# A change to a kernel

A Trainium2 kernel in Tile for eight cores. Each change is traced through the code before it is run; then its result is given, and at the end why.

## The kernel

This version passes the check below.

~~~python
from concourse import mybir
F32 = mybir.dt.float32
F16 = mybir.dt.float16
BF = mybir.dt.bfloat16
U32 = mybir.dt.uint32
I32 = mybir.dt.int32
ACTF = mybir.ActivationFunctionType
OP = mybir.AluOpType
AX = mybir.AxisListType
T, D, V, E, FF = 112, 256, 375, 8, 1024
NB, JB = 3, 16
VP, VJ = 125, 3
G = E + 1
EPS = 1e-5
ALL8 = ("core_a", "core_b", "hbm")
def input_shard_spec():
    return {
        "x": (ALL8, None, None),
        "ctx_1024": (ALL8, None, None),
        "L0_ffn_w1": (ALL8, None, None),
        "L0_ffn_b1": (ALL8, None),
        "L0_ffn_w2": (ALL8, None, None),
        "L0_ffn_b2": (ALL8, None),
    }
def kernel(tc, ins, outs):
    nc = tc.nc
    x_in, ctx_in = ins["x"], ins["ctx_1024"]
    gw_in = ins["L0_ffn_gate_w"]
    w1_in, b1_in, w2_in, b2_in = (ins["L0_ffn_" + n] for n in ("w1", "b1", "w2", "b2"))
    out = outs[0]
    pe, dve, act, pool = nc.tensor, nc.vector, nc.scalar, nc.gpsimd
    with (
        tc.sbuf_pool(name="sb", bufs=1) as sb,
        tc.psum_pool(name="psH", bufs=3) as psH,
        tc.psum_pool(name="psY", bufs=3) as psY,
        tc.psum_pool(name="psC", bufs=1) as psC,
    ):
        recv = sb.tile([128, E, 2, NB, JB], BF, name="recv")
        yr = [sb.tile([128, D], BF, name=f"yr{i}") for i in range(NB)]
        every = sb.tile([T, E, D], BF, name="every")
        shared = [recv[:], *[t[:] for t in yr], every[:]]
        def dummies(n, cols=512):
            d_ps = psY.tile([128, 512], F32, name="d_ps", tag="y")
            for _ in range(n):
                pe.matmul(d_ps[:, :cols], lhsT=zeros[:, :128], rhs=zeros[:, :cols], start=True, stop=True)
        with (
            tc.collective(replica_groups=[list(range(8))], shared_outs=shared, sems=NB + 2) as cc,
            tc.manual_schedule(),
        ):
            ctx = sb.tile([VP, VJ, D], BF, name="ctx")
            nc.sync.dma_start(out=ctx[:], in_=ctx_in[0].rearrange("(p j) d -> p j d", j=VJ))
            x_sb = sb.tile([T, D], BF, name="x_sb")
            pool.dma_start(out=x_sb[:], in_=x_in[0])
            gw = sb.tile([128, 2, E], BF, name="gw")
            nc.sync.dma_start(out=gw[:], in_=gw_in[:, :].rearrange("(k p) e -> p k e", p=128))
            b1r = sb.tile([8, 128], BF, name="b1r")
            nc.sync.dma_start(out=b1r[:], in_=b1_in[0].rearrange("(c p) -> c p", p=128))
            b2r = sb.tile([1, D], BF, name="b2r")
            nc.sync.dma_start(out=b2r[:], in_=b2_in[:, :])
            w1 = sb.tile([128, 2, FF], BF, name="w1")
            nc.sync.dma_start(out=w1[:], in_=w1_in[0].rearrange("(k p) f -> p k f", p=128))
            w2 = sb.tile([128, 8, D], BF, name="w2")
            nc.sync.dma_start(out=w2[:], in_=w2_in[0].rearrange("(c p) d -> p c d", p=128))
            zeros = sb.tile([128, 512], BF, name="zeros")
            dve.memset(zeros[:], 0.0)
            avg = sb.tile([128, 128], BF, name="avg")
            dve.memset(avg[:], 1.0 / D)
            ident = sb.tile([128, 128], BF, name="ident")
            pool.memset(ident[:], 1.0)
            pool.affine_select(out=ident[:], in_=ident[:], compare_op=OP.is_equal, fill=0.0,
                               base=0, pattern=[[-1, 128]], channel_multiplier=1)
            identh = sb.tile([128, 128], F16, name="identh")
            dve.tensor_copy(out=identh[:], in_=ident[:])
            mhalf = sb.tile([T, 1], F32, name="mhalf")
            dve.memset(mhalf[:], -0.5)
            ones_h = sb.tile([1, 128], F16, name="ones_h")
            dve.memset(ones_h[:], 1.0)
            ones_b = sb.tile([1, 128], BF, name="ones_b")
            dve.memset(ones_b[:], 1.0)
            gch = sb.tile([128, 2, G], F16, name="gch")
            dve.memset(gch[:], 1.0 / D)
            gcl = sb.tile([128, 2, G], F16, name="gcl")
            dve.memset(gcl[:], 0.0)
            utri = sb.tile([T, T], F16, name="utri")
            pool.memset(utri[:], 1.0)
            pool.affine_select(out=utri[:], in_=utri[:], compare_op=OP.is_ge, fill=0.0,
                               base=0, pattern=[[1, T]], channel_multiplier=-1)
            iota_e = sb.tile([T, E], U32, name="iota_e")
            pool.iota(iota_e[:], pattern=[[1, E]], base=0, channel_multiplier=0)
            base_e = sb.tile([1, E], F16, name="base_e")
            pool.iota(base_e[:], pattern=[[128, E]], base=0, channel_multiplier=0,
                      allow_small_or_imprecise_dtypes=True)
            dummies(3)
            st1 = sb.tile([T, 6], F32, name="st1")
            dve.bn_stats(out=st1[:], in_=x_sb[:])
            mv1 = sb.tile([T, 2], F32, name="mv1")
            dve.bn_aggr(out=mv1[:], in_=st1[:])
            xch = sb.tile([T, D], F16, name="xch")
            dve.tensor_scalar(out=xch[:], in0=x_sb[:], scalar1=mv1[:, 0:1], scalar2=None, op0=OP.subtract)
            xcl = sb.tile([T, D], F16, name="xcl")
            dve.scalar_tensor_tensor(out=xcl[:], in0=x_sb[:], scalar=mv1[:, 0:1], in1=xch[:],
                                     op0=OP.subtract, op1=OP.subtract)
            nmx1 = sb.tile([T, 1], F32, name="nmx1")
            rs1 = sb.tile([T, 1], F32, name="rs1")
            pool.tensor_scalar(out=rs1[:], in0=mv1[:, 1:2], scalar1=EPS, scalar2=None, op0=OP.add)
            pool.tensor_tensor(out=rs1[:], in0=rs1[:], in1=mhalf[:], op=OP.pow)
            nrs1 = sb.tile([T, 1], F32, name="nrs1")
            pool.tensor_scalar(out=nrs1[:], in0=rs1[:], scalar1=-1.0, scalar2=None, op0=OP.mult)
            pool.tensor_scalar(out=nmx1[:], in0=mv1[:, 0:1], scalar1=-1.0, scalar2=None, op0=OP.mult)
            iota_s = sb.tile([T, NB, E, JB], F16, name="iota_s")
            pool.iota(iota_s[:], pattern=[[JB, NB], [128, E], [1, JB]], base=1, channel_multiplier=0,
                      allow_small_or_imprecise_dtypes=True)
            ctxT = sb.tile([128, 2, VJ, VP], BF, name="ctxT")
            cps = []
            for k in range(2):
                c_ps = psH.tile([128, VJ, 128], BF, name="c_ps", tag="h")
                for j in range(VJ):
                    pe.transpose(c_ps[:, j, :VP], ctx[:, j, k * 128:(k + 1) * 128], ident[:VP, :VP])
                cps.append(c_ps)
            xh_ps = psC.tile([128, 2, T], F16, name="xh_ps", tag="c0")
            for k in range(2):
                pe.transpose(xh_ps[:, k, :], xch[:, k * 128:(k + 1) * 128], identh[:T, :T])
            xl_ps = psC.tile([128, 2, T], F16, name="xl_ps", tag="c1")
            for k in range(2):
                pe.transpose(xl_ps[:, k, :], xcl[:, k * 128:(k + 1) * 128], identh[:T, :T])
            dve.tensor_copy(out=ctxT[:, 0, :, :], in_=cps[0][:, :, :VP])
            act.copy(out=ctxT[:, 1, :, :], in_=cps[1][:, :, :VP])
            xhT = sb.tile([128, 2, T], F16, name="xhT")
            dve.tensor_copy(out=xhT[:], in_=xh_ps[:])
            xlT = sb.tile([128, 2, T], F16, name="xlT")
            dve.tensor_copy(out=xlT[:], in_=xl_ps[:])
            s_ps = psH.tile([T, VJ, VP], F32, name="s_ps", tag="h")
            for n, (lhs, k) in enumerate(((xhT, 0), (xlT, 0), (xhT, 1), (xlT, 1))):
                pe.matmul(s_ps[:], lhsT=lhs[:, k, :], rhs=ctxT[:, k, :, :], start=(n == 0), stop=(n == 3))
            gm_ps = psY.tile([128, E], F32, name="gm_ps", tag="y")
            for k in range(2):
                pe.matmul(gm_ps[:], lhsT=avg[:], rhs=gw[:, k, :], start=(k == 0), stop=(k == 1))
            gc = sb.tile([128, 2, E], F32, name="gc")
            dve.tensor_tensor(out=gc[:], in0=gw[:], in1=gm_ps[:, None, :].broadcast_to([128, 2, E]), op=OP.subtract)
            dve.tensor_copy(out=gch[:, :, :E], in_=gc[:])
            dve.tensor_tensor(out=gcl[:, :, :E], in0=gc[:], in1=gch[:, :, :E], op=OP.subtract)
            cg_ps = psY.tile([VP, VJ, G], F32, name="cg_ps", tag="y")
            for j in range(VJ):
                for n, (g, k) in enumerate(((gch, 0), (gch, 1), (gcl, 0), (gcl, 1))):
                    pe.matmul(cg_ps[:, j, :], lhsT=ctxT[:, k, j, :], rhs=g[:, k, :], start=(n == 0), stop=(n == 3))
            xg_ps = psY.tile([T, E], F32, name="xg_ps", tag="y")
            terms = [(a, g, k) for a, g in ((xhT, gch), (xhT, gcl), (xlT, gch)) for k in range(2)]
            for n, (a, g, k) in enumerate(terms):
                pe.matmul(xg_ps[:], lhsT=a[:, k, :], rhs=g[:, k, :E], start=(n == 0), stop=(n == 5))
            nmx = sb.tile([T, 1], F32, name="nmx")
            junk = sb.tile([T, VJ, VP], BF, name="junk")
            dve.tensor_scalar(out=junk[:], in0=s_ps[:], scalar1=nrs1[:], scalar2=3.0e38,
                              op0=OP.mult, op1=OP.min, accum_out=nmx[:])
            prob = sb.tile([T, VJ, VP], F16, name="prob")
            ssum = sb.tile([T, 1], F32, name="ssum")
            act.activation(out=prob[:], in_=s_ps[:], func=ACTF.Exp, bias=nmx[:], scale=rs1[:], accum_out=ssum[:])
            cgh = sb.tile([VP, VJ, G], F16, name="cgh")
            dve.tensor_copy(out=cgh[:], in_=cg_ps[:])
            cgl = sb.tile([VP, VJ, G], F16, name="cgl")
            dve.tensor_tensor(out=cgl[:], in0=cg_ps[:], in1=cgh[:], op=OP.subtract)
            xl = sb.tile([T, G], F32, name="xl")
            dve.memset(xl[:, E:G], 0.0)
            dve.tensor_copy(out=xl[:, :E], in_=xg_ps[:])
            pT_ps = psC.tile([VP, VJ, T], F16, name="pT_ps", tag="c0")
            for j in range(VJ):
                pe.transpose(pT_ps[:, j, :], prob[:, j, :], identh[:T, :T])
            rsum = sb.tile([T, 1], F32, name="rsum")
            dve.reciprocal(out=rsum[:], in_=ssum[:])
            dgh = sb.tile([T, T], F16, name="dgh")
            dve.tensor_scalar(out=dgh[:], in0=identh[:T, :T], scalar1=ssum[:], scalar2=None, op0=OP.mult)
            pT = sb.tile([VP, VJ, T], F16, name="pT")
            dve.tensor_copy(out=pT[:], in_=pT_ps[:])
            u_ps = psY.tile([T, D], F32, name="u_ps", tag="y")
            pe.matmul(u_ps[:], lhsT=dgh[:], rhs=x_sb[:], start=True, stop=False)
            for j in range(VJ):
                pe.matmul(u_ps[:], lhsT=pT[:, j, :], rhs=ctx[:, j, :], start=False, stop=(j == VJ - 1))
            lp_ps = psC.tile([T, G], F32, name="lp_ps", tag="c1")
            for n, (g, j) in enumerate([(g, j) for g in (cgh, cgl) for j in range(VJ)]):
                pe.matmul(lp_ps[:], lhsT=pT[:, j, :], rhs=g[:, j, :], start=(n == 0), stop=(n == 5))
            lg = sb.tile([T, G], F32, name="lg")
            dve.scalar_tensor_tensor(out=lg[:], in0=lp_ps[:], scalar=rsum[:], in1=xl[:], op0=OP.mult, op1=OP.add)
            mx8 = sb.tile([T, 8], F32, name="mx8")
            dve.max(out=mx8[:], in_=lg[:, :E])
            d2 = sb.tile([T, 1], F32, name="d2")
            dve.tensor_scalar(out=d2[:], in0=lg[:, E:G], scalar1=lg[:, E:G], scalar2=EPS,
                              op0=OP.mult, op1=OP.subtract)
            m2 = sb.tile([T, 1], F32, name="m2")
            dve.tensor_tensor(out=m2[:], in0=lg[:, E:G], in1=mv1[:, 0:1], op=OP.add)
            ix8 = sb.tile([T, 8], U32, name="ix8")
            dve.max_index(out=ix8[:], in_max=mx8[:], in_values=lg[:, :E])
            oneh = sb.tile([T, E], F16, name="oneh")
            dve.tensor_tensor(out=oneh[:], in0=iota_e[:], in1=ix8[:, 0:1].broadcast_to([T, E]), op=OP.is_equal)
            pos_ps = psC.tile([T, E], F32, name="pos_ps", tag="c1")
            pe.matmul(pos_ps[:], lhsT=ones_h[:, :T], rhs=base_e[:], start=True, stop=False)
            pe.matmul(pos_ps[:], lhsT=utri[:], rhs=oneh[:], start=False, stop=True)
            sq = sb.tile([T, D], F32, name="sq")
            vs2 = sb.tile([T, 1], F32, name="vs2")
            act.activation(out=sq[:], in_=u_ps[:], func=ACTF.Square, bias=nmx1[:], scale=rsum[:], accum_out=vs2[:])
            v2 = sb.tile([T, 1], F32, name="v2")
            dve.tensor_scalar(out=v2[:], in0=vs2[:], scalar1=1.0 / D, scalar2=d2[:], op0=OP.mult, op1=OP.subtract)
            rs2 = sb.tile([T, 1], F32, name="rs2")
            pool.tensor_tensor(out=rs2[:], in0=v2[:], in1=mhalf[:], op=OP.pow)
            xc2 = sb.tile([T, D], F16, name="xc2")
            dve.tensor_scalar(out=xc2[:], in0=u_ps[:], scalar1=rsum[:], scalar2=m2[:], op0=OP.mult, op1=OP.subtract)
            x2 = sb.tile([T, D], F32, name="x2")
            act.activation(out=x2[:], in_=u_ps[:], func=ACTF.Copy, scale=rsum[:])
            junk8 = sb.tile([T, E], F32, name="junk8")
            slot = sb.tile([T, 1], F32, name="slot")
            dve.tensor_tensor_reduce(out=junk8[:], in0=pos_ps[:], in1=oneh[:], scale=1.0, scalar=0.0,
                                     op0=OP.mult, op1=OP.add, accum_out=slot[:])
            P = sb.tile([T, NB, E, JB], F16, name="P")
            dve.tensor_scalar(out=P[:], in0=iota_s[:], scalar1=slot[:], scalar2=rs2[:], op0=OP.is_equal, op1=OP.mult)
            dummies(2)
            msg = sb.tile([128, E, 2, NB, JB], BF, name="msg")
            for k in range(2):
                g_ps = psH.tile([128, NB, E, JB], F32, name="g_ps", tag="h")
                pe.matmul(g_ps[:], lhsT=xc2[:, k * 128:(k + 1) * 128], rhs=P[:], start=True, stop=True)
                dst = msg[:, :, k, :, :].rearrange("p e i j -> p i e j")
                if k == 0:
                    dve.tensor_copy(out=dst, in_=g_ps[:])
                else:
                    act.copy(out=dst, in_=g_ps[:])
            cc.remote_dma_broadcast_einops(recv[:].rearrange("p r k i j -> p r (k i j)"),
                                           msg[:].rearrange("p s k i j -> p s (k i j)"),
                                           remote_sem=cc.sems[0], rearrange="R p S f -> S p R f")
            cc.wait_inc(cc.sems[0], 16, acquire=[recv[:]])
            nb = sb.tile([T, 1], F32, name="nb")
            dve.tensor_scalar(out=nb[:], in0=mx8[:, 0:1], scalar1=rs2[:], scalar2=-1.0, op0=OP.mult, op1=OP.mult)
            wsum = sb.tile([T, 1], F32, name="wsum")
            act.activation(out=junk8[:], in_=lg[:, :E], func=ACTF.Exp, bias=nb[:], scale=rs2[:], accum_out=wsum[:])
            b1T_ps = psC.tile([128, 8], BF, name="b1T_ps", tag="c1")
            pe.transpose(b1T_ps[:], b1r[:], ident[:8, :8])
            b1T = sb.tile([128, 8], F32, name="b1T")
            dve.tensor_copy(out=b1T[:], in_=b1T_ps[:])
            wt = sb.tile([T, 1], F32, name="wt")
            dve.tensor_tensor(out=wsum[:], in0=wsum[:], in1=rs2[:], op=OP.mult)
            dve.reciprocal(out=wt[:], in_=wsum[:])
            warm = sb.tile([T, 1], F32, name="warm")
            act.activation(out=warm[:], in_=rs2[:], func=ACTF.Gelu)
            PT = sb.tile([128, NB, T], F16, name="PT")
            for i in range(NB):
                pt_ps = psC.tile([128, T], F16, name="pt_ps", tag="c0")
                pe.transpose(pt_ps[:], P[:, i, :, :], identh[:T, :T])
                dve.tensor_copy(out=PT[:, i, :], in_=pt_ps[:])
            dummies(1)
            y_ps = [psY.tile([128, D], F32, name=f"y_ps{i}", tag="y") for i in range(NB)]
            for i in range(NB):
                pe.matmul(y_ps[i][:], lhsT=ones_b[:], rhs=b2r[:], start=True, stop=False)
            hT = [sb.tile([128, NB, 128], BF, name=f"hT{c}") for c in range(8)]
            def up(c):
                h_ps = psH.tile([128, NB, E, JB], F32, name="h_ps", tag="h")
                for k in range(2):
                    pe.matmul(h_ps[:], lhsT=w1[:, k, c * 128:(c + 1) * 128],
                              rhs=recv[:, :, k, :, :].rearrange("p r i j -> p i r j"),
                              start=(k == 0), stop=(k == 1))
                act.activation(out=hT[c][:], in_=h_ps[:].rearrange("p i r j -> p i (r j)"),
                               func=ACTF.Gelu, bias=b1T[:, c:c + 1], scale=1.0)
            def down(c):
                for i in range(NB):
                    pe.matmul(y_ps[i][:], lhsT=hT[c][:, i, :], rhs=w2[:, c, :], start=False, stop=(c == 7))
            for c in range(8):
                up(c)
                if c >= 2:
                    down(c - 2)
            down(6)
            down(7)
            yb = [sb.tile([128, D], BF, name=f"yb{i}") for i in range(NB)]
            for i in range(NB):
                if i == 1:
                    act.copy(out=yb[i][:], in_=y_ps[i][:])
                else:
                    dve.tensor_copy(out=yb[i][:], in_=y_ps[i][:])
                cc.remote_dma_broadcast_einops(yr[i][:], yb[i][:], remote_sem=cc.sems[1 + i],
                                               rearrange="R (S a) f -> S (R a) f")
                cc.wait_inc(cc.sems[1 + i], 16, acquire=[yr[i][:]])
            o_ps = psC.tile([T, D], F32, name="o_ps", tag="c1")
            for i in range(NB):
                pe.matmul(o_ps[:], lhsT=PT[:, i, :], rhs=yr[i][:], start=(i == 0), stop=(i == NB - 1))
            res = sb.tile([T, D], BF, name="res")
            dve.scalar_tensor_tensor(out=res[:], in0=o_ps[:], scalar=wt[:], in1=x2[:], op0=OP.mult, op1=OP.add)
            cc.remote_dma_broadcast_einops(every[:], res[:], remote_sem=cc.sems[NB + 1], repeat="R p f -> S p R f")
            cc.wait_inc(cc.sems[NB + 1], 16, acquire=[every[:]])
            nc.sync.dma_start(out=out[:, :, :].rearrange("r p f -> p r f"), in_=every[:])
~~~

## The check

Each version is built for the chip and then run in the instruction-level simulator with its race detector on. The run must end, and the outputs must be finite and agree with the reference within bounds. A version can fail by a data race, a semaphore race, a deadlock, NaN or inf, wrong values, a read of memory that it has not written, or a refusal by the build. The simulator fills memory that was never written with NaN and refuses most reads of bytes that still belong to an earlier tile. Tile gives a tile its slot at its first write; tiles of one tag take their slots in the order in which the code first writes them, while other ready work may be reordered; a deadlock over slots is found when the kernel is built.

## Change 1, to the kernel above

~~~diff
--- before.py
+++ after.py
@@ -1,4 +1,5 @@
 from concourse import mybir
+from concourse.replica_groups import CoreAddress, get_dma_mask_from_physical, logical_to_physical_core_id
 F32 = mybir.dt.float32
 F16 = mybir.dt.float16
 BF = mybir.dt.bfloat16
@@ -12,6 +13,7 @@
 VP, VJ = 125, 3
 G = E + 1
 EPS = 1e-5
+NARM = 128
 ALL8 = ("core_a", "core_b", "hbm")
 def input_shard_spec():
     return {
@@ -22,6 +24,9 @@
         "L0_ffn_w2": (ALL8, None, None),
         "L0_ffn_b2": (ALL8, None),
     }
+def peer_masks(chip, node):
+    phys = [logical_to_physical_core_id(8 * chip + r, node) for r in range(8)]
+    return [get_dma_mask_from_physical(phys[r], phys[0]) for r in range(1, 8)]
 def kernel(tc, ins, outs):
     nc = tc.nc
     x_in, ctx_in = ins["x"], ins["ctx_1024"]
@@ -50,7 +55,7 @@
             ctx = sb.tile([VP, VJ, D], BF, name="ctx")
             nc.sync.dma_start(out=ctx[:], in_=ctx_in[0].rearrange("(p j) d -> p j d", j=VJ))
             x_sb = sb.tile([T, D], BF, name="x_sb")
-            pool.dma_start(out=x_sb[:], in_=x_in[0])
+            nc.scalar.dma_start(out=x_sb[:], in_=x_in[0])
             gw = sb.tile([128, 2, E], BF, name="gw")
             nc.sync.dma_start(out=gw[:], in_=gw_in[:, :].rearrange("(k p) e -> p k e", p=128))
             b1r = sb.tile([8, 128], BF, name="b1r")
@@ -237,15 +242,14 @@
             dve.reciprocal(out=wt[:], in_=wsum[:])
             warm = sb.tile([T, 1], F32, name="warm")
             act.activation(out=warm[:], in_=rs2[:], func=ACTF.Gelu)
+            y_ps = [psY.tile([128, D], F32, name=f"y_ps{i}", tag="y") for i in range(NB)]
+            for i in range(NB):
+                pe.matmul(y_ps[i][:], lhsT=ones_b[:], rhs=b2r[:], start=True, stop=False)
             PT = sb.tile([128, NB, T], F16, name="PT")
-            for i in range(NB):
-                pt_ps = psC.tile([128, T], F16, name="pt_ps", tag="c0")
-                pe.transpose(pt_ps[:], P[:, i, :, :], identh[:T, :T])
-                dve.tensor_copy(out=PT[:, i, :], in_=pt_ps[:])
-            dummies(1)
-            y_ps = [psY.tile([128, D], F32, name=f"y_ps{i}", tag="y") for i in range(NB)]
-            for i in range(NB):
-                pe.matmul(y_ps[i][:], lhsT=ones_b[:], rhs=b2r[:], start=True, stop=False)
+            pt_ps = psC.tile([128, NB, T], F16, name="pt_ps", tag="c0")
+            for i in range(NB):
+                pe.transpose(pt_ps[:, i, :], P[:, i, :, :], identh[:T, :T])
+            dve.tensor_copy(out=PT[:], in_=pt_ps[:])
             hT = [sb.tile([128, NB, 128], BF, name=f"hT{c}") for c in range(8)]
             def up(c):
                 h_ps = psH.tile([128, NB, E, JB], F32, name="h_ps", tag="h")
@@ -278,6 +282,15 @@
                 pe.matmul(o_ps[:], lhsT=PT[:, i, :], rhs=yr[i][:], start=(i == 0), stop=(i == NB - 1))
             res = sb.tile([T, D], BF, name="res")
             dve.scalar_tensor_tensor(out=res[:], in0=o_ps[:], scalar=wt[:], in1=x2[:], op0=OP.mult, op1=OP.add)
-            cc.remote_dma_broadcast_einops(every[:], res[:], remote_sem=cc.sems[NB + 1], repeat="R p f -> S p R f")
-            cc.wait_inc(cc.sems[NB + 1], 16, acquire=[every[:]])
-            nc.sync.dma_start(out=out[:, :, :].rearrange("r p f -> p r f"), in_=every[:])
+            total = sum(bin(m).count("1") for m in peer_masks(0, 0))
+            for arm in tc.SwitchCoreId([mybir.EngineType.Pool], n=NARM):
+                rank = arm.logical % 8
+                if rank == 0:
+                    cc.wait_inc(cc.sems[NB + 1], total, acquire=[every[:]])
+                else:
+                    phys = logical_to_physical_core_id(arm.logical - rank, arm.node_id_4)
+                    to = CoreAddress.from_physical(phys)
+                    cc.remote_dma(every[:, rank, :], res[:], remote_sem=cc.sems[NB + 1], pid=to.pnc,
+                                  routing_id=to.rid, dma_engine_mask=get_dma_mask_from_physical(arm.pa.phys, phys))
+            nc.sync.dma_start(out=out[0], in_=res[:])
+            nc.sync.dma_start(out=out[1:, :, :].rearrange("r p f -> p r f"), in_=every[:, 1:, :])
~~~

### Trace

1. The diff, hunk by hunk.
 - Imports and `NARM = 128`: names only.
 - `peer_masks`: a host-side list of seven DMA-engine masks, from ranks 1 to 7 towards rank 0.
 - `x_sb` load: moves from the Pool queue to the Scalar queue, same destination.
 - `y_ps` bias matmuls move ahead of the `PT` transposes, and `dummies(1)` goes. Tag `y` has 3 slots.
 - `pt_ps` becomes a single [128, 3, 112] F16 tile in tag `c0` with one copy out.
 - Tail: the all-to-all broadcast of `res` becomes a Pool switch over 128 arms. Rank 0 waits on `cc.sems[NB + 1]`, and the other ranks send `res` to row `rank` of `every`. The output is then written by two sync DMAs, from `res` and from `every[:, 1:, :]`.

2. Can the Scalar queue load `x_sb`? The Trainium skill's DMA page allows a casting DMA only from GpSimd, so dtype matters. `x_sb` is BF. `ctx`, `w1` and `w2` are BF tiles loaded by `nc.sync.dma_start`, which cannot cast, so those inputs arrive as bf16. The dtype of `x_in` is not printed, but nothing sets it apart from its siblings. The readers `bn_stats`, `xch`, `xcl` and the `u_ps` matmul still take `x_sb` after a tracked write.

3. Tag `y`: first writes run `d_ps` (3 matmuls), `gm_ps`, `cg_ps`, `xg_ps`, `u_ps`, `d_ps` (2 matmuls), then `y_ps0`, `y_ps1`, `y_ps2`. `y_ps0`, `y_ps1` and `y_ps2` are live together and take all 3 slots, so they need the release of `u_ps`, whose readers are `sq`, `xc2` and `x2`. All are written earlier and none depends on `y_ps`. Does removing `dummies(1)` drop a needed wait? It wrote only a scratch tile that nobody read. No cycle forms.

4. `pt_ps`: 3 × 112 × 2 = 672 bytes, within one 2048-byte bank. For i = 0 the transpose writes columns 0 to 111, for i = 1 columns 112 to 223, for i = 2 columns 224 to 335. The PSUM page says a 2-byte transpose writes pairs; each run has 112 elements and starts at byte 0, 224 or 448, all multiples of 4. It overwrites and never accumulates, so clearing the bank's bits harms nothing. The input `P[:, i, :, :]` is [112, 128], giving [128, 112]. The single copy waits for all three transposes. Tag `c0` last held `pT_ps`, released after the `pT` copy. The bank total stays 3 + 3 + 2 = 8.

5. The accumulation in `y_ps`: the bias matmul has `start=True`, and the eight `down` matmuls follow with `start=False`. Each `y_ps` tile occupies its own bank, so the transposes between them touch another bank. Bits survive from bias to `down(7)`.

6. The tail on rank 0. Seven peers each run one `cc.remote_dma` into `every[:, rank, :]`, rank 1 to 7, 112 × 256 bf16 each. The wait total is the summed popcount of the seven masks. Each sender uses `get_dma_mask_from_physical(arm.pa.phys, phys)`, while the total comes from chip 0, node 0. For chip 0 these are the same calls with the same arguments. The Trainium skill's DMA page says each participating engine posts its increment after its data, so a sum of engine bits fits; the helper's convention is not printed. The broadcast into this semaphore is gone, so no other increment can satisfy the wait. The acquire on `every[:]` orders the later sync read after the Pool wait. `out[0]` takes rank 0's own `res`, and rows 1 to 7 take the peers' rows. Rank 0's result is complete.

7. The tail on rank 3, a middle trip. Its arm takes the `else` branch: it sends `res` to `every[:, 3, :]` on rank 0 and waits for nothing. Who writes `every[:, 1:, :]` in rank 3's own SBUF? The removed broadcast with `repeat="R p f -> S p R f"` was its only writer. Every new remote destination is rank 0's core, since `to` comes from `arm.logical - rank`. No memset touches `every`. The tile has its own name and therefore holds no earlier data of this kernel.

8. After the switch, both output DMAs lie outside the arms, so rank 3 executes them too. `out=out[1:, :, :]...` from `every[:, 1:, :]` copies seven rows never written there, which the simulator holds as NaN. `out[0]` on rank 3 receives rank 3's `res`, which belongs in row 3. The last trip, rank 7, behaves the same. Before the change every core wrote the whole, correct output.

9. Could that be harmless? It would be if only rank 0's `out` were compared. No output shard spec is printed, and the check says outputs must be finite and that reads of unwritten memory fail. The routing to one rank looks designed for a first-core output, so this remains an open line outside the printed code.

10. Deadlock in the switch: senders need only `res`, which depends on earlier exchanges kept whole on all cores. Rank 0's wait needs the seven sends, none of which waits on rank 0's arm. No cycle appears. `res` is read by both the remote send and a sync DMA, two reads with no conflict.

11. Weighing. PSUM, slots, the `x_sb` queue and the semaphore total close. What stands is ranks 1 to 7 copying unwritten rows of `every` to their output, on every schedule. As printed, this should surface as NaN in the outputs, or be reported as an unwritten read. A pass needs the comparison to cover only rank 0 and the simulator to tolerate the NaN copy, which the deliberate gather makes plausible. The forecast leans towards NaN.

Verdict before the run: it produces NaN or inf (chance of passing: 42 in 100).

### Result

The version read memory that it had not written, or went out of bounds.

~~~text
concourse.bass_interp.WorkerFailure: Worker process crashed during simulation: 2 (exit code 1), 3 (exit code 1), 4 (exit code 1), 5 (exit code 1), 7 (exit code 1), 8 (exit code 1)
Worker 2 raised RuntimeError: Attempt to read data for sbuf tensor every_110 (id: 10) accessed memory that's uninitialized
(The other workers' errors are in this exception's `raised`, and on stderr.)
~~~

## Why change 1 failed

Another version passed the same check. Against the failing version:

~~~diff
--- before.py
+++ after.py
@@ -13,7 +13,7 @@
 VP, VJ = 125, 3
 G = E + 1
 EPS = 1e-5
-NARM = 128
+NARM = 512
 ALL8 = ("core_a", "core_b", "hbm")
 def input_shard_spec():
     return {
@@ -283,14 +283,14 @@
             res = sb.tile([T, D], BF, name="res")
             dve.scalar_tensor_tensor(out=res[:], in0=o_ps[:], scalar=wt[:], in1=x2[:], op0=OP.mult, op1=OP.add)
             total = sum(bin(m).count("1") for m in peer_masks(0, 0))
-            for arm in tc.SwitchCoreId([mybir.EngineType.Pool], n=NARM):
+            for arm in tc.SwitchCoreId([mybir.EngineType.Pool, mybir.EngineType.SP], n=NARM):
                 rank = arm.logical % 8
                 if rank == 0:
                     cc.wait_inc(cc.sems[NB + 1], total, acquire=[every[:]])
+                    nc.sync.dma_start(out=out[0], in_=res[:])
+                    nc.sync.dma_start(out=out[1:, :, :].rearrange("r p f -> p r f"), in_=every[:, 1:, :])
                 else:
                     phys = logical_to_physical_core_id(arm.logical - rank, arm.node_id_4)
                     to = CoreAddress.from_physical(phys)
                     cc.remote_dma(every[:, rank, :], res[:], remote_sem=cc.sems[NB + 1], pid=to.pnc,
                                   routing_id=to.rid, dma_engine_mask=get_dma_mask_from_physical(arm.pa.phys, phys))
-            nc.sync.dma_start(out=out[0], in_=res[:])
-            nc.sync.dma_start(out=out[1:, :, :].rearrange("r p f -> p r f"), in_=every[:, 1:, :])
~~~

The line at fault is the second of the two output DMAs after the switch; the first reads `res`, which every core has written. `nc.sync.dma_start(out=out[1:, :, :].rearrange("r p f -> p r f"), in_=every[:, 1:, :])` runs on every core, while the only writer left for `every` is `cc.remote_dma(every[:, rank, :], ...)`, whose target `arm.logical - rank` is always rank 0's core. The removed broadcast with `repeat="R p f -> S p R f"` had filled `every` on all eight cores, which protected the same read in the passing kernel.

On ranks 1 to 7 nothing ever writes their own `every`. The read is not stopped by the semaphore either: by the settled tool facts, a dependent after the join waits for the largest count announced by any arm, and the join pads the other arms up to it. So the DMA goes ahead and reads unwritten SBUF, and the checker's rule on uninitialized reads ends the worker. The message names `every_110`.

The repair adds `mybir.EngineType.SP` to the switch and puts both DMAs in the `rank == 0` arm, after its `cc.wait_inc`. That removes the bad read rather than hiding it. `NARM` has no part in this read.

On a chip (not run), those cores would store leftover SBUF bytes. Whether anyone uses their `out` is not printed, so harm there is unclear.

The trace in hindsight. Steps 7 and 8 decided it: the sends reach only rank 0, yet every core reads rows 1 to 7.

Step 6 is false in "orders the later sync read after the Pool wait": `cc.wait_inc` executes nothing by default, and the later read of `every` itself waits for the count.

Step 11's "The forecast leans towards NaN" names the wrong symptom. The read was refused before any output was compared; the step's other branch, "reported as an unwritten read", is what happened.

Step 9's doubt is settled: the read alone fails, whichever output is compared. Steps 2 and 6 guessed at the dtype of `x_in` and at the mask convention; the passing version keeps both lines. The byte (672) and bank (8) counts hold.

To carry over. When an all-to-all push is replaced by a gather to one core, list every core that still reads the destination tile after the switch, and check that something writes that core's own copy.
